# A change to a kernel

A Trainium2 kernel in raw Bass. Each change is traced through the code before it is run; then its result is given, and at the end why.

## The inputs

From the reference program:

~~~python
kernel_name = 'mk_conv_attn_hybrid_d2_conv_nchw512_r4_a742fb'
~~~

The reference program's inputs, by name, type and shape:

~~~text
x: float32 [4, 128, 16, 16]
L0_conv_gn_g: float32 [128]
L0_conv_gn_b: float32 [128]
L0_conv_pin_w: float32 [128, 128]
L0_conv_pin_b: float32 [128]
L0_conv_ln1_g: float32 [128]
L0_conv_ln1_b: float32 [128]
L0_conv_vproj_w: float32 [128, 128]
L0_conv_vproj_b: float32 [128]
L0_conv_mvp_w: float32 [128, 128]
L0_conv_mvp_b: float32 [128]
L0_conv_soff_w: float32 [128, 128]
L0_conv_soff_b: float32 [128]
L0_conv_attw_w: float32 [128, 64]
L0_conv_attw_b: float32 [64]
L0_conv_mop_w: float32 [128, 128]
L0_conv_mop_b: float32 [128]
L0_conv_dout_w: float32 [128, 128]
L0_conv_dout_b: float32 [128]
L0_conv_ln3_g: float32 [128]
L0_conv_ln3_b: float32 [128]
L0_conv_geglu_w: float32 [128, 1024]
L0_conv_geglu_b: float32 [1024]
L0_conv_dense_w: float32 [512, 128]
L0_conv_dense_b: float32 [128]
L0_conv_pout_w: float32 [128, 128]
L0_conv_pout_b: float32 [128]
L1_attn_wq: float32 [128, 128]
L1_attn_wk: float32 [128, 128]
L1_attn_wv: float32 [128, 128]
L1_attn_wproj: float32 [128, 128]
L1_ffn_gate_weight: float32 [16, 128]
L1_ffn_w1: float32 [16, 512, 128]
L1_ffn_w2: float32 [16, 128, 512]
~~~

## The kernel

This version passes the check below. Parts that the changes do not touch are left out, as marked.

~~~python
from contextlib import ExitStack
import concourse.bass as bass
from concourse import mybir
ALU = mybir.AluOpType
ACT = mybir.ActivationFunctionType
AX_X = mybir.AxisListType.X
F32 = mybir.dt.float32
BF16 = mybir.dt.bfloat16
F32R = mybir.dt.float32r
U32 = mybir.dt.uint32
I32 = mybir.dt.int32
P = 128
B, C, HW = 4, 128, 256
T = B * HW
TILES = T // P
HALF = T // 2
NH, DH, NP = 8, 16, 8
HP = NH * NP
GROUPS = 8
NK = 3
# ... lines 21 to 25 left out
E, TOPK, F = 16, 2, 512
FT = F // P
GE = 4
EPS = 1e-5
ROUND = 1.5 * 2 ** 23
def columns(**widths):
    at, where = 0, {}
    for name, n in widths.items():
# ... lines 34 to 40 stand in the diff
RAT, RTOTAL = columns(mvp_b=C, soff_b=2 * HP, attw_b=HP, pin_b=C, dout_b=C, pout_b=C)
def build(nc, x, weights, vectors, rows, w1_t, w2_t, out):
    with ExitStack() as ctx:
        def sb(name, shape, dt=F32):
            return ctx.enter_context(nc.sbuf_tensor(name, shape, dt))
        def sem(name):
            return ctx.enter_context(nc.semaphore(name))
        ps = ctx.enter_context(nc.psum_tensor("ps", [P, 8, 512], F32))
# ... lines 49 to 54 stand in the diff
        one_less_sq = sb("one_less_sq", [P, 1])
        expert_i = sb("expert_i", [P, E], I32)
# ... lines 57 to 60 left out
        one_c = sb("one_c", [P, 1])
        zero_c = sb("zero_c", [P, E])
        shift_c = sb("shift_c", [P, NK])
# ... lines 64 to 69 left out
        w_sb = sb("w_sb", [P, WTOTAL])
        v_sb = sb("v_sb", [P, VTOTAL])
        r_sb = sb("r_sb", [P, RTOTAL])
# ... lines 73 to 77 left out
        def W(name):
            a, b = WAT[name]
            return w_sb[:, a:b]
        def V(name, j=0):
            a, _ = VAT[name]
            return v_sb[:, a + j:a + j + 1]
        def R(name):
            a, b = RAT[name]
            return r_sb[:, a:b]
# ... lines 87 to 89 left out
        xn = sb("xn", [P, T])
        t0_k = tok("t0_k")
        nrm = tok("nrm")
        q_c = sb("q_c", [P, T])
        msda_c = xn
# ... lines 95 to 109 left out
        gn_g = sb("gn_g", [P, B, 2])
# ... lines 111 to 113 left out
        gn_shift = sb("gn_shift", [P, B])
        ln_st = sb("ln_st", [P, TILES, 6])
# ... lines 116 to 127 stand in the diff
        lmax = sb("lmax", [P, TILES * NH])
        lsum = sb("lsum", [P, TILES * NH])
        aw = sb("aw", [P, TILES * NH, NP])
        y_pos = sb("y_pos", [P, TILES, HP])
        y_half = sb("y_half", [P, TILES, HP])
        pair = sb("pair", [P, TILES, HP])
        pair_sq = sb("pair_sq", [P, TILES, HP])
        terms = sb("terms", [P, TILES, NH, 4, NP], BF16)
        y_rest = sb("y_rest", [P, TILES, HP])
# ... lines 137 to 143 stand in the diff
        val_p = [arena[:, hot_words + i * n_val // 2:hot_words + (i + 1) * n_val // 2].bitcast(BF16).rearrange(
            "r (b h k d) -> r b h k d", b=B, h=NH, k=NK) for i in range(PARTS)]
        at_r = hot_words + PARTS * n_val // 2
        val_r = arena[:, at_r:at_r + n_val].rearrange("r (b h k d) -> r b h k d", b=B, h=NH, k=NK)
# ... lines 148 to 172 left out
        chosen_t = pair[:, :, :].rearrange("e a b -> e (a b)").bitcast(BF16)
        gap = sb("gap", [P, TILES])
        e2 = sb("e2", [P, TILES])
        e2p = sb("e2p", [P, TILES])
# ... lines 177 to 183 stand in the diff
        z2_l = t0_k[:, :, :].rearrange("c t k -> c (t k)")
        silu_junk = y_half[:, :, :].bitcast(BF16).rearrange("f a b -> f (a b)")
        h_sum = sb("h_sum", [P, E, FT])
        h_mean = sb("h_mean", [P, 2, FT])
        h_col = sb("h_col", [P, 2, FT, E])
        y_mean = sb("y_mean", [E, P])
# ... lines 190 to 199 stand in the diff
        lns = {n: {k: sem(f"{n}_{k}") for k in ("var", "std", "rstd", "norm", "turned", "out")}
# ... lines 201 to 208 stand in the diff
            "msda_mm msda_c_ready out_mm t1_ready t1_mm t1_c_ready")
        gate_mm, lin_mm, gelu_ready, ff_ready, x1_mm, x1_ready = sems(
            "gate_mm lin_mm gelu_ready ff_ready x1_mm x1_ready")
        qk_mm, high_ready, qk_ready, v_mm, v_ready, v_zeroed, v_placed = sems(
            "qk_mm high_ready qk_ready v_mm v_ready v_zeroed v_placed")
        sc_mm, nmax_ready, nt_mm, nmax_t_ready, st_mm, prob_ready, pv_mm = sems(
# ... lines 215 to 220 left out
        z2_parted, w1h_ready, w1_parted, mb_mm, xm_ready, h_mm, h_used = sems(
            "z2_parted w1h_ready w1_parted mb_mm xm_ready h_mm h_used")
        hmean_ready, hcol_ready, y_mm, y_ready, moe_mm, y_out_ready = sems(
# ... lines 224 to 226 left out
        def four(t, h):
# ... lines 228 to 246 stand in the diff
            sp.dma_start(w2_sb, w2_t).then_inc(ld_w2, 16)
            with sp.Fori(0, E // 2 - 1) as i:
                for n in range(2):
                    sp.wait_ge(w1_parted, 2 * i + n + 1)
                    sp.dma_start(w1_sb[:, n, :], w1_t[bass.ds(2 * i + 2 + n, 1)].rearrange("e d f -> (e d) f")).then_inc(
# ... lines 252 to 258 left out
        def _(pool):
# ... lines 260 to 265 left out
            nc.gpsimd.affine_select(out=gm, in_=gm, compare_op=ALU.is_ge, fill=0.0, base=0,
                                    pattern=[[-per, GROUPS], [0, per]], channel_multiplier=1).then_inc(pool_step, 1)
            pool.wait_ge(pool_step, 3)
            nc.gpsimd.affine_select(out=gm, in_=gm, compare_op=ALU.is_ge, fill=0.0, base=per - 1,
                                    pattern=[[per, GROUPS], [0, per]], channel_multiplier=-1).then_inc(consts, 1)
            nc.gpsimd.affine_select(out=ident[:, :], in_=ident[:, :], compare_op=ALU.not_equal, fill=1.0,
                                    base=0, pattern=[[-1, P]], channel_multiplier=1).then_inc(consts, 1)
            nc.gpsimd.iota(row_i[:, :], pattern=[[0, 1]], base=0, channel_multiplier=1).then_inc(consts, 1)
# ... lines 274 to 280 stand in the diff
            for k, (op, fill) in enumerate([(ALU.is_equal, 0.0), (ALU.not_equal, 1.0), (ALU.not_equal, 1.0)]):
# ... lines 282 to 287 stand in the diff
                pool.wait_ge(v_zeroed, slot + 1)
                for i in range(4):
                    nc.gpsimd.memset(v_wide[:, slot, :, i::4, 32 * i + AD:32 * i + AD + 1], 1.0)
            def place_values(b, slot):
                for i in range(4):
                    ins = nc.gpsimd.tensor_tensor(
# ... lines 294 to 311 left out
            with pool.Fori(0, E // 2) as i:
                for n in range(2):
                    pool.wait_ge(ld_w1[n], 16 * i + 16)
                    pool.wait_ge(h_mm, 2 * FT * i + FT * n + FT)
                    nc.gpsimd.tensor_tensor(w1_h[:, n, :], w1_sb[:, n, :],
                                            one_c[:, 0:1].to_broadcast([P, F]), ALU.mult).then_inc(w1h_ready, 1)
                    pool.wait_ge(w1h_ready, 2 * i + n + 1)
# ... lines 319 to 324 stand in the diff
                for h in range(2):
                    act.wait_ge(s["var"], h + 1)
                    nc.scalar.activation(ln_std[:, 4 * h:4 * h + 4], ln_mv[:, 4 * h:4 * h + 4, 1], ACT.Sqrt,
                                         bias=eps_c[:, 0:1]).then_inc(s["std"], 1)
            def ln_out(s, bank, dst, gain=1.0, bias=0.0):
                for h in range(2):
                    act.wait_ge(s["turned"], 4 * (h + 1))
                    nc.scalar.activation(half(dst, h), ps[:, bank + h, :], ACT.Identity,
                                         scale=gain, bias=bias).then_inc(s["out"], 1)
# ... lines 334 to 373 stand in the diff
            ln_std_of(lns["ln3"])
            ln_out(lns["ln3"], 4, hn, V("ln3_g"), V("ln3_b"))
# ... lines 376 to 395 left out
            def exp_scores(b, h):
                act.wait_ge(st_mm, AH * b + h + 1)
                act.wait_ge(pv_mm, AH * b + h + 1)
                nc.scalar.activation(prob_t[:, h % 2, :], ps[:, 2 + h % 2, :], ACT.Exp).then_inc(prob_ready, 1)
            def attend(b, slot, last):
                for h in range(AH):
                    exp_scores(b, h)
                    if h in (0, 1) and not last:
                        for n in (2 * h, 2 * h + 1):
# ... lines 405 to 411 stand in the diff
                act.wait_ge(v_mm, 4 * (h + 1))
                nc.scalar.activation(v_k[:, 4 * h:4 * h + 4, :].rearrange("k t c -> k (t c)"), ps[:, 2 + h, :], ACT.Copy).then_inc(v_ready, 1)
            with act.Fori(0, B // 2 - 1) as i:
# ... lines 415 to 438 left out
        def _(dve):
            count = [0]
            def link(ins):
                count[0] += 1
                ins.then_inc(dve_step, 1)
                dve.wait_ge(dve_step, count[0])
            def ln_stats(s, src, h):
                for t in range(4 * h, 4 * h + 4):
                    ins = nc.vector.bn_stats(ln_st[:, t, :], src[:, t, :])
                link(ins)
                for t in range(4 * h, 4 * h + 4):
                    ins = nc.vector.bn_aggr(ln_mv[:, t, :], ln_st[:, t, :])
                ins.then_inc(s["var"], 1)
            def ln_apply(s, src):
                for h in range(2):
                    dve.wait_ge(s["std"], h + 1)
                    nc.vector.reciprocal(ln_rstd[:, 4 * h:4 * h + 4], ln_std[:, 4 * h:4 * h + 4]).then_inc(s["rstd"], 1)
                    dve.wait_ge(s["rstd"], h + 1)
                    dve.wait_ge(s["var"], h + 1)
                    for t in range(4 * h, 4 * h + 4):
                        nc.vector.tensor_scalar(nrm[:, t, :], src[:, t, :], ln_mv[:, t, 0:1], ln_rstd[:, t:t + 1],
                                                ALU.subtract, ALU.mult).then_inc(s["norm"], 1)
# ... lines 461 to 468 left out
            link(ins)
            for b in range(B):
                ins = nc.vector.bn_aggr(gn_mv[:, b, :], gn_st[:, b, :])
            link(ins)
# ... lines 473 to 484 stand in the diff
            for b in range(B):
# ... lines 486 to 508 stand in the diff
            for n, scale in enumerate((AD ** -0.5, 1.0)):
                low = row_group[:, n + 1:n + 2]
# ... lines 511 to 552 stand in the diff
            link(nc.vector.tensor_reduce(l3, logits, AX_X, ALU.max))
            nc.vector.tensor_tensor(a4, logits, l3.unsqueeze(3).to_broadcast([P, TILES, NH, NP]),
# ... lines 555 to 564 stand in the diff
            link(nc.vector.tensor_tensor(aw[:, :, :], aw[:, :, :],
# ... lines 566 to 575 stand in the diff
                    for c in range(2):
                        dve.wait_ge(g_ready, 4 * i + 2 * u + c + 1 + G_CREDIT)
                        dve.wait_ge(prod_free, 4 * i + 2 * u + c + 1)
                        g = ps[:, 4 + 2 * c:6 + 2 * c, 0:NP * NK * DH].rearrange("q b (n d) -> q b n d", d=DH)
                        w = wk3[:, 4 * c + u:4 * c + u + 3:2, bass.ds(i * NP, NP), :].rearrange("q b p k -> q b (p k)")
                        nc.vector.tensor_tensor(prod[:, c, :, :, :], g,
                                                w.unsqueeze(3).to_broadcast([P, 2, NP * NK, DH]),
                                                ALU.mult).then_inc(g_free, 1)
                    for c in range(2):
                        dve.wait_ge(g_free, 4 * i + 2 * u + c + 1 + FREE_CREDIT)
                        nc.vector.tensor_reduce(msda[:, 4 * c + u:4 * c + u + 3:2, bass.ds(i, 1), :].rearrange(
                                                    "q b h d -> q b (h d)"),
# ... lines 588 to 594 stand in the diff
                dve.wait_ge(t0_ready, 3 + h)
                nc.vector.tensor_tensor(t1_k[:, 4 * h:4 * h + 4, :], psum4(2 + h), t0_k[:, 4 * h:4 * h + 4, :],
                                        ALU.add).then_inc(t1_ready, 1)
# ... lines 598 to 633 left out
            def attend(b, slot, last):
# ... lines 635 to 643 left out
                dve.wait_ge(inv_ready, b + 1)
# ... lines 645 to 651 stand in the diff
                row_max(0, h)
            max_rows(0, 0)
            with dve.Fori(0, B // 2 - 1) as i:
# ... lines 655 to 670 left out
            nc.vector.tensor_tensor(gap[:, :], top[:, :, 1], top[:, :, 0], ALU.subtract).then_inc(gap_ready, 1)
            for t in range(TILES):
                ins = nc.vector.max_index(top_i[:, t, :], top[:, t, :], lg[:, t, :])
            link(ins)
            link(nc.vector.tensor_copy(top_f[:, :, :], top_i[:, :, 0:TOPK]))
            ex = expert_f[:, :].unsqueeze(1).to_broadcast([P, TILES, E])
# ... lines 677 to 683 stand in the diff
            nc.vector.memset(lmax[:, 0:1], 0.0).then_inc(h_mm, H_CREDIT)
            nc.vector.memset(lmax[:, 1:2], 0.0).then_inc(h_used, FREE_CREDIT)
# ... lines 686 to 736 left out
        def _(pe):
            def turn(s, bank):
                for t in range(TILES):
                    pe.wait_ge(s["norm"], t + 1)
                    nc.tensor.transpose(ps[:, bank + t // 4, P * (t % 4):P * (t % 4) + P], nrm[:, t, :],
                                        ident[:, :]).then_inc(s["turned"], 1)
            def tile_of(bank, t):
                return ps[:, bank + t // 4, P * (t % 4):P * (t % 4) + P]
# ... lines 745 to 789 stand in the diff
                for p in (2 * c, 2 * c + 1):
                    ins = nc.tensor.matmul(ps[:, 2 * (c % 2) + p % 2, :],
                                           sel[:, bass.ds(i % 4, 1), p, :].rearrange("k h j -> k (h j)"),
                                           terms_t[:, bass.ds(i // 4, 1), u * HALF:(u + 1) * HALF].rearrange(
                                               "k g q -> k (g q)"))
                ins.then_inc(dist_mm, 1)
            def gather(i, u, b):
# ... lines 797 to 800 left out
                for p in range(NP):
                    for s in range(PARTS):
                        rhs = val_p[s][:, b, bass.ds(i, 1), :, :].rearrange("r h k d -> r (h k d)")
                        ins = nc.tensor.matmul(ps[:, 4 + b, p * NK * DH:(p + 1) * NK * DH], hot[:, u, p, b, :], rhs,
                                               start=(s == 0), stop=(s == PARTS - 1))
                if b % 2:
                    ins.then_inc(g_ready, 1)
# ... lines 808 to 823 stand in the diff
            for t in range(TILES):
                nc.tensor.matmul(tile_of(2, t), q_c[:, t * P:(t + 1) * P], W("dout"), start=(t % 4 == 0), stop=False,
                                 skip_group_check=True)
            for t in range(TILES):
                if t == 0:
                    pe.wait_ge(prod_free, 4 * NH + FREE_CREDIT)
                nc.tensor.transpose(tile_of(0, t), msda[:, t, :, :].rearrange("q h d -> q (h d)"),
# ... lines 831 to 837 stand in the diff
                nc.tensor.transpose(tile_of(6, t), t1_k[:, t, :], ident[:, :]).then_inc(t1_mm, 1)
            turn(lns["ln3"], 4)
# ... lines 840 to 855 left out
                nc.tensor.matmul(tile_of(4, t), t1_c[:, cols], W("pout"), start=False, stop=False)
# ... lines 857 to 934 left out
            pe.wait_ge(lns["lna"]["out"], 2)
            for n in range(4):
# ... lines 937 to 943 stand in the diff
            pe.wait_ge(v_ready, 2)
# ... lines 945 to 959 left out
            for t in range(TILES):
                pe.wait_ge(x2_ready, t // 4 + 1)
                nc.tensor.transpose(tile_of(6, t), x2_k[:, t, :], ident[:, :]).then_inc(x2_mm, 1)
            for t in range(TILES):
                pe.wait_ge(lns["lnf"]["out"], t // 4 + 1)
# ... lines 965 to 971 stand in the diff
            pe.wait_ge(x2_c_ready, 2)
            for t in range(TILES):
                ins = nc.tensor.matmul(ps[:, 7, 0:E], ones_mean[:, :], chosen[:, t, :], start=(t == 0), stop=(t == TILES - 1))
# ... lines 975 to 1042 left out
    soff_b = L("soff_b").reshape(HP, 2).transpose(1, 0).reshape(2 * HP)
# ... lines 1044 to 1052 left out
        weights=np.concatenate([parts[n] for n in WAT], axis=1),
# ... lines 1054 to 1068 left out
~~~

## The check

Each version is built for the chip and then run in the instruction-level simulator with its race detector on. The run must end, and the outputs must be finite and agree with the reference within bounds. A version can fail by a data race, a semaphore race, a deadlock, NaN or inf, wrong values, a read of memory that it has not written, or a refusal by the build. The simulator fills memory that was never written with NaN and refuses most reads of bytes that still belong to an earlier tile. The race detector takes semaphore waits and drains, with what follows from them, as order. Queue order serves between TensorE's matmuls and transposes, except in the row-tile case below; on another engine it does not order a compute instruction's write after an earlier compute instruction's read, whatever the distance. It also counts as data races, when nothing orders them, two engines on one PSUM bank and 32-partition quadrant, reads included; two matmuls from different row tiles of one tiling mode into one bank and quadrant; and two Pool instructions in which different Q7 cores both read or both write the same 16 partitions, the cores being counted from each operand's start partition. A wait on an engine's compute instruction covers its earlier compute instructions. Most reads of SBUF or PSUM bytes last written under another tensor's name are refused, padding included.

## Change 1, to the kernel above

~~~diff
--- before.py
+++ after.py
@@ -34,7 +34,7 @@
         where[name] = (at, at + n)
         at += n
     return where, at
-WAT, WTOTAL = columns(pin=C, vprojT=C, mvp=C, soff=2 * HP, attw=HP, mopT=C, dout=C,
+WAT, WTOTAL = columns(pin=C, vprojT=C, mvp=C, mopT=C, dout=C, soff=2 * HP, attw=HP,
                       geglu=2 * GE * P, denseT=GE * P, pout=C, wq=AH * HROWS, wk=AH * HROWS, wv=C, wproj=C, gate=E)
 VAT, VTOTAL = columns(gn_g=1, gn_b=1, ln1_g=1, ln1_b=1, vproj_b=1, mop_b=1,
                       ln3_g=1, ln3_b=1, geglu_b=2 * GE, dense_b=1)
@@ -49,6 +49,7 @@
         ones_mean = sb("ones_mean", [P, P])
         ident = sb("ident", [P, P])
         ident_b = sb("ident_b", [P, P], BF16)
+        ident_less = sb("ident_less", [P, P])
         group_mean = sb("group_mean", [P, P])
         row_i = sb("row_i", [P, 1], I32)
         row_f = sb("row_f", [P, 1])
@@ -116,12 +117,13 @@
         ln_mv = sb("ln_mv", [P, TILES, 2])
         ln_std = sb("ln_std", [P, TILES])
         ln_rstd = sb("ln_rstd", [P, TILES])
-        w_val = sb("w_val", [P, P])
-        w_out = sb("w_out", [P, P])
+        fused = sb("fused", [P, 4, P])
+        w_val = fused[:, 0, :]
+        w_out = fused[:, 1, :]
         w_dp = sb("w_dp", [P, GE, P])
         bias_c = sb("bias_c", [P, 3, P])
-        b_val = sb("b_val", [P, P])
-        b_out = sb("b_out", [P, P])
+        b_val = fused[:, 2, :]
+        b_out = fused[:, 3, :]
         b_dp = sb("b_dp", [P, P])
         proj = sb("proj", [P, TILES, 3 * HP])
         hat_x = sb("hat_x", [P, TILES, HP])
@@ -137,7 +139,6 @@
         hat_y = sb("hat_y", [P, NK, TILES, HP])
         wk3 = sb("wk3", [P, TILES, HP, NK])
         terms_t = sb("terms_t", [P, 2, T], BF16)
-        val = sb("val", [P, B, NH, NK, DH])
         n_val = B * NH * NK * DH
         hot_words = 2 * NP * HALF // 2
         hot = arena[:, 0:hot_words].bitcast(BF16).rearrange("r (u p b q) -> r u p b q", u=2, p=NP, b=B)
@@ -177,7 +178,7 @@
         rw1 = sb("rw1", [P, TILES])
         rw2 = sb("rw2", [P, TILES])
         route = sb("route", [P, TILES, E])
-        route_t = val[0:E, :, :, :, :].rearrange("e b h k d -> e (b h k d)")[:, 0:T]
+        route_t = terms[0:E, :, :, :, :].rearrange("e t h c p -> e (t h c p)").bitcast(F32)
         cnt = sb("cnt", [P, E])
         inv_cnt = sb("inv_cnt", [P, E])
         z2_h = nrm[:, :, :].rearrange("c t k -> c (t k)")
@@ -190,10 +191,11 @@
         def sems(names):
             return [sem(n) for n in names.split()]
         ld_x = [sem(f"ld_x{b}") for b in range(B)]
-        ld_v, ld_r, ld_wa, ld_wb, ld_w2 = sems("ld_v ld_r ld_wa ld_wb ld_w2")
+        ld_v, ld_r, ld_wa, ld_wb, ld_wc, ld_w2 = sems("ld_v ld_r ld_wa ld_wb ld_wc ld_w2")
         ld_w1 = sems("ld_w1_even ld_w1_odd")
         stored, pool_step, dve_step, consts, sel_ready, dve_consts = sems(
             "stored pool_step dve_step consts sel_ready dve_consts")
+        bias_ready, = sems("bias_ready")
         gn_moments, gn_grouped, gn_varied, gn_stded, xn_ready = sems(
             "gn_moments gn_grouped gn_varied gn_stded xn_ready")
         pin_mm, t0_ready, fuse_mm, fuse_ready = sems("pin_mm t0_ready fuse_mm fuse_ready")
@@ -201,8 +203,8 @@
                for n in ("ln1", "ln3", "lna", "lnf")}
         proj_mm, proj_ready, val_mm, val_ready, val_p0, val_r1, val_p1 = sems(
             "proj_mm proj_ready val_mm val_ready val_p0 val_r1 val_p1")
-        logit_sub, logit_exp, x_abs, hat_x_ready, rest_ready, y_abs, hat_y_ready = sems(
-            "logit_sub logit_exp x_abs hat_x_ready rest_ready y_abs hat_y_ready")
+        y_halved, pair_ready, sq_ready, logit_sub, logit_exp, x_sided, hat_x_ready, rest_ready, y_sided, hat_y_ready = sems(
+            "y_halved pair_ready sq_ready logit_sub logit_exp x_sided hat_x_ready rest_ready y_sided hat_y_ready")
         terms_ready, terms_mm, terms_t_ready, wk3_ready = sems("terms_ready terms_mm terms_t_ready wk3_ready")
         dist_mm, hot_ready, g_ready, g_free, prod_free = sems("dist_mm hot_ready g_ready g_free prod_free")
         msda_mm, msda_c_ready, out_mm, t1_ready, t1_mm, t1_c_ready = sems(
@@ -228,19 +230,24 @@
             return t[:, 4 * h:4 * h + 4, :].rearrange("k t c -> k (t c)")
         def rows4(t):
             return t.unsqueeze(1).to_broadcast([P, 4, P])
+        def proj_ps(h):
+            return ps[:, 4 * h:4 * h + 2, :].rearrange("k a (t n) -> k (a t) n", t=2)[:, :, 0:3 * HP]
+        def val_ps(b):
+            return ps[:, (6, 7, 2, 3)[b], 0:NK * C]
         def psum4(bank):
             return ps[:, bank, :].rearrange("k (t c) -> k t c", t=4)
         HOT_CREDIT, G_CREDIT, FREE_CREDIT, H_CREDIT, Y_CREDIT, O_CREDIT = 2, 3, 2, 2 * FT, 2, 1
         block = ctx.enter_context(nc.Block())
         @block.sync
         def _(sp):
-            a = WAT["attw"][1]
+            a, b1 = WAT["mvp"][1], WAT["attw"][1]
             for b in range(B):
                 sp.dma_start(x_sb[:, b * HW:(b + 1) * HW], x[b]).then_inc(ld_x[b], 16)
             sp.dma_start(v_sb[:, :], vectors).then_inc(ld_v, 16)
             sp.dma_start(w_sb[:, 0:a], weights[:, 0:a]).then_inc(ld_wa, 16)
             sp.dma_start(r_sb[:, :], rows.to_broadcast([P, RTOTAL])).then_inc(ld_r, 16)
-            sp.dma_start(w_sb[:, a:], weights[:, a:]).then_inc(ld_wb, 16)
+            sp.dma_start(w_sb[:, a:b1], weights[:, a:b1]).then_inc(ld_wb, 16)
+            sp.dma_start(w_sb[:, b1:], weights[:, b1:]).then_inc(ld_wc, 16)
             for n in range(2):
                 sp.dma_start(w1_sb[:, n, :], w1_t[n]).then_inc(ld_w1[n], 16)
             sp.wait_ge(g_ready, 4 * NH + G_CREDIT)
@@ -274,7 +281,10 @@
             nc.gpsimd.iota(expert_i[:, :], pattern=[[1, E]], base=0, channel_multiplier=0).then_inc(consts, 1)
             nc.gpsimd.iota(own_i[:, :, :], pattern=[[1, E], [-1, E]], base=0, channel_multiplier=0).then_inc(consts, 1)
             nc.gpsimd.memset(terms[:, :, :, :, :], 0.0).then_inc(consts, 1)
-            nc.gpsimd.memset(val[:, :, :, :, :], 0.0).then_inc(consts, 1)
+            nc.gpsimd.affine_select(out=ident_less[:, :], in_=one_c[:, 0:1].to_broadcast([P, P]), compare_op=ALU.is_equal,
+                                    fill=0.0, base=0, pattern=[[-1, P]], channel_multiplier=1).then_inc(pool_step, 1)
+            pool.wait_ge(pool_step, 4)
+            nc.gpsimd.memset(ident_less[:, P - 1:P], 0.0).then_inc(consts, 1)
             s3 = sel[:, :, :, :].rearrange("k h p j -> k (h p) j")
             nc.gpsimd.iota(s3, pattern=[[0, 4 * NP], [-2, P]], base=0, channel_multiplier=0,
                            allow_small_or_imprecise_dtypes=True).then_inc(sel_ready, 1)
@@ -282,6 +292,19 @@
                 pool.wait_ge(sel_ready, k + 1)
                 nc.gpsimd.affine_select(out=sel[:, :, :, :], in_=sel[:, :, :, :], compare_op=op, fill=fill, base=-NP * k,
                                         pattern=[[-32, 4], [-1, NP], [0, P]], channel_multiplier=1).then_inc(sel_ready, 1)
+            def hat(out, at, k, spare, sided, ready, n):
+                nc.gpsimd.tensor_scalar(out, at, 1.0 - k, 1.0, ALU.add, ALU.min)
+                nc.gpsimd.tensor_scalar(spare, at, float(-k), 0.0, ALU.add, ALU.max).then_inc(sided, 1)
+                pool.wait_ge(sided, n + 1)
+                nc.gpsimd.tensor_tensor(out, out, spare, ALU.subtract).then_inc(ready, 1)
+            pool.wait_ge(proj_ready, 4)
+            hat(hat_x[:, :, :], proj[:, :, 0:HP], 0, hat_y[:, 0, :, :], x_sided, hat_x_ready, 0)
+            pool.wait_ge(hat_x_ready, 1)
+            pool.wait_ge(rest_ready, 1)
+            for k in range(NK):
+                hat(hat_y[:, k, :, :], y_rest[:, :, :], k, hat_y[:, k + 1, :, :] if k + 1 < NK else y_half[:, :, :],
+                    y_sided, hat_y_ready, k)
+                pool.wait_ge(hat_y_ready, k + 1)
             pool.wait_ge(x1_mm, TILES)
             for slot in range(2):
                 nc.gpsimd.memset(v_wide[:, slot, :, :, :], 0.0).then_inc(v_zeroed, 1)
@@ -319,6 +342,7 @@
                     nc.gpsimd.tensor_tensor(w1_l[:, n, :], w1_sb[:, n, :], w1_h[:, n, :].bitcast(F32),
                                             ALU.subtract).then_inc(w1_parted, 1)
         CONSTS = 7
+        VALUE_ORDER = (2, 3, 0, 1)
         @block.scalar
         def _(act):
             def ln_std_of(s):
@@ -334,40 +358,54 @@
             act.wait_ge(dve_consts, 1)
             act.wait_ge(gn_varied, 1)
             nc.scalar.activation(gn_std[:, :], gn_var[:, :], ACT.Sqrt, bias=eps_c[:, 0:1]).then_inc(gn_stded, 1)
+            for h in range(2):
+                act.wait_ge(pin_mm, 4 * (h + 1))
+                nc.scalar.activation(four(t0_k, h), ps[:, h, :], ACT.Copy).then_inc(t0_ready, 1)
             ln_std_of(lns["ln1"])
+            act.wait_ge(fuse_mm, 1)
+            nc.scalar.activation(fused[:, :, :].rearrange("c n k -> c (n k)"), ps[:, 4, :], ACT.Copy).then_inc(fuse_ready, 1)
+            act.wait_ge(fuse_mm, 2)
+            nc.scalar.activation(w_dp[:, :, :].rearrange("c n k -> c (n k)"), ps[:, 5, :], ACT.Copy).then_inc(fuse_ready, 1)
+            nc.scalar.activation(b_dp[:, :], ps[:, 6, 0:P], ACT.Copy).then_inc(fuse_ready, 1)
             act.wait_ge(ld_v, 16)
             ln_out(lns["ln1"], 2, q_c, V("ln1_g"), V("ln1_b"))
-            act.wait_ge(proj_ready, TILES)
-            nc.scalar.activation(hat_x[:, :, :], proj[:, :, 0:HP], ACT.Abs).then_inc(x_abs, 1)
-            act.wait_ge(x_abs, 1)
-            nc.scalar.activation(hat_x[:, :, :], hat_x[:, :, :], ACT.Relu, scale=-1.0, bias=1.0).then_inc(hat_x_ready, 1)
-            act.wait_ge(val_ready, B * NK)
-            nc.scalar.activation(val_p[0], val[:, :, :, :, :], ACT.Copy).then_inc(val_p0, 1)
+            for h in range(2):
+                act.wait_ge(proj_mm, 4 * (h + 1))
+                for j in range(2):
+                    t = 4 * h + 2 * j
+                    nc.scalar.activation(proj[:, t:t + 2, :], proj_ps(h)[:, 2 * j:2 * j + 2, :], ACT.Copy).then_inc(
+                        proj_ready, 1)
+            act.wait_ge(pair_ready, 1)
+            nc.scalar.activation(pair_sq[:, :, :], pair[:, :, :], ACT.Square).then_inc(sq_ready, 1)
+            def value_rows(s, b):
+                return s[:, b, :, :, :].rearrange("r h k d -> r k h d")
+            def first_part(n, b):
+                act.wait_ge(val_mm, n + 1)
+                nc.scalar.activation(value_rows(val_p[0], b), val_ps(b).rearrange("r (k h d) -> r k h d", k=NK, h=NH),
+                                     ACT.Copy).then_inc(val_p0, 1)
+            for n, b in enumerate(VALUE_ORDER[:3]):
+                first_part(n, b)
             for g in range(2):
                 act.wait_ge(terms_mm, TILES * (g + 1))
-                nc.scalar.activation(terms_t[:, g, :], ps[:, 3 + g, :].bitcast(BF16), ACT.Copy).then_inc(terms_t_ready, 1)
-            act.wait_ge(rest_ready, 1)
-            for k in range(NK):
-                nc.scalar.activation(hat_y[:, k, :, :], y_rest[:, :, :], ACT.Abs,
-                                     bias=shift_c[:, k:k + 1]).then_inc(y_abs, 1)
-            for k in range(NK):
-                act.wait_ge(y_abs, k + 1)
-                nc.scalar.activation(hat_y[:, k, :, :], hat_y[:, k, :, :], ACT.Relu,
-                                     scale=-1.0, bias=1.0).then_inc(hat_y_ready, 1)
-            act.wait_ge(val_r1, 1)
-            nc.scalar.activation(val_p[1], val_r, ACT.Copy).then_inc(val_p1, 1)
-            act.wait_ge(logit_sub, 1)
-            nc.scalar.activation(aw[:, :, :], aw[:, :, :], ACT.Exp).then_inc(logit_exp, 1)
-            def one_hots(i, u):
+                nc.scalar.activation(terms_t[:, g, :], ps[:, g, :].bitcast(BF16), ACT.Copy).then_inc(terms_t_ready, 1)
+            first_part(3, VALUE_ORDER[3])
+            def one_hots(i, u, which=range(NP // 2)):
                 act.wait_ge(g_ready, 4 * i + 2 * u + 1)
-                for c in range(NP // 2):
+                for c in which:
                     act.wait_ge(dist_mm, 8 * i + 4 * u + c + 1)
                     nc.scalar.activation(hot[:, u, 2 * c:2 * c + 2, :, :],
                                          ps[:, 2 * (c % 2):2 * (c % 2) + 2, :].rearrange("r p (b q) -> r p b q", b=B),
                                          ACT.Relu, scale=-1.0, bias=one_less_sq[:, 0:1]).then_inc(hot_ready, 1)
-            with act.Fori(0, NH) as i:
-                for u in range(2):
-                    one_hots(i, u)
+            one_hots(0, 0, range(0, 2))
+            act.wait_ge(val_r1, B)
+            nc.scalar.activation(val_p[1], val_r, ACT.Copy).then_inc(val_p1, 1)
+            one_hots(0, 0, range(2, 4))
+            act.wait_ge(logit_sub, 1)
+            nc.scalar.activation(aw[:, :, :], aw[:, :, :], ACT.Exp).then_inc(logit_exp, 1)
+            with act.Fori(0, NH - 1) as i:
+                one_hots(i, 1)
+                one_hots(i + 1, 0)
+            one_hots(NH - 1, 1)
             for h in range(2):
                 act.wait_ge(msda_mm, 4 * (h + 1))
                 nc.scalar.activation(half(msda_c, h), ps[:, h, :], ACT.Copy).then_inc(msda_c_ready, 1)
@@ -405,7 +443,7 @@
                             high_parts(b + 1, 1 - slot, n)
                 act.wait_ge(pv_mm, AH * b + AH + FREE_CREDIT)
                 nc.scalar.activation(o_raw, ps[:, 4, :], ACT.Copy).then_inc(o_raw_ready, 1)
-            act.wait_ge(dve_consts, 6)
+            act.wait_ge(dve_consts, 2)
             for n in range(4):
                 high_parts(0, 0, n)
             for h in range(2):
@@ -473,12 +511,16 @@
             link(nc.vector.tensor_tensor(gn_sq[:, :], gn_mv[:, :, 0], gn_mv[:, :, 0], ALU.mult))
             nc.vector.tensor_tensor(gn_mv[:, :, 1], gn_mv[:, :, 1], gn_sq[:, :], ALU.add).then_inc(gn_moments, 1)
             dve.wait_ge(gn_grouped, 1)
-            link(nc.vector.tensor_copy(gn_g[:, :, :], ps[:, 0, 0:2 * B].rearrange("c (b m) -> c b m", b=B)))
+            link(nc.vector.tensor_copy(gn_g[:, :, :], ps[:, 7, 0:2 * B].rearrange("c (b m) -> c b m", b=B)))
             link(nc.vector.tensor_tensor(gn_sq[:, :], gn_g[:, :, 0], gn_g[:, :, 0], ALU.mult))
             nc.vector.tensor_tensor(gn_var[:, :], gn_g[:, :, 1], gn_sq[:, :], ALU.subtract).then_inc(gn_varied, 1)
+            dve.wait_ge(ld_v, 16)
+            dve.wait_ge(dve_consts, 1)
+            for n, name in enumerate(("vproj_b", "mop_b", "dense_b")):
+                nc.vector.tensor_scalar(bias_c[:, n, :], ones_mean[:, :], float(P), V(name),
+                                        ALU.mult, ALU.mult).then_inc(bias_ready, 1)
             dve.wait_ge(gn_stded, 1)
             link(nc.vector.reciprocal(gn_std[:, :], gn_std[:, :]))
-            dve.wait_ge(ld_v, 16)
             link(nc.vector.tensor_scalar(gn_scale[:, :], gn_std[:, :], V("gn_g"), None, ALU.mult))
             link(nc.vector.tensor_tensor(gn_sq[:, :], gn_g[:, :, 0], gn_scale[:, :], ALU.mult))
             link(nc.vector.tensor_scalar(gn_shift[:, :], gn_sq[:, :], -1.0, V("gn_b"), ALU.mult, ALU.add))
@@ -486,23 +528,13 @@
                 cols = slice(b * HW, (b + 1) * HW)
                 nc.vector.tensor_scalar(xn[:, cols], x_sb[:, cols], gn_scale[:, b:b + 1], gn_shift[:, b:b + 1],
                                         ALU.mult, ALU.add).then_inc(xn_ready, 1)
-            for n, name in enumerate(("vproj_b", "mop_b", "dense_b")):
-                nc.vector.tensor_scalar(bias_c[:, n, :], ones_mean[:, :], float(P), V(name),
-                                        ALU.mult, ALU.mult).then_inc(dve_consts, 1)
-            dve.wait_ge(ld_r, 16)
-            for h in range(2):
-                dve.wait_ge(pin_mm, 4 * (h + 1))
-                nc.vector.tensor_tensor(t0_k[:, 4 * h:4 * h + 4, :], psum4(h), rows4(R("pin_b")), ALU.add).then_inc(t0_ready, 1)
-                dve.wait_ge(t0_ready, h + 1)
-                ln_stats(lns["ln1"], t0_k, h)
             dve.wait_ge(consts, CONSTS)
             nc.vector.tensor_copy(ident_b[:, :], ident[:, :])
             nc.vector.tensor_copy(expert_f[:, :], expert_i[:, :])
             nc.vector.tensor_scalar(own_f[:, :, :], own_i[:, :, :], 0.0, None, ALU.is_equal)
             link(nc.vector.tensor_copy(row_f[:, :], row_i[:, :]))
             link(nc.vector.tensor_tensor(one_less_sq[:, :], row_f[:, :], row_f[:, :], ALU.mult))
-            nc.vector.tensor_scalar(one_less_sq[:, :], one_less_sq[:, :], -1.0, 1.0, ALU.mult, ALU.add).then_inc(dve_consts, 1)
-            ln_apply(lns["ln1"], t0_k)
+            nc.vector.tensor_scalar(one_less_sq[:, :], one_less_sq[:, :], -1.0, 1.0, ALU.mult, ALU.add)
             link(nc.vector.tensor_reduce(row_groups[:, :, :], ident[:, :].rearrange("p (u g i) -> p u g i", u=2, g=4),
                                          AX_X, ALU.add))
             link(nc.vector.tensor_tensor(row_group[:, :], row_groups[:, 0, :], row_groups[:, 1, :], ALU.add))
@@ -511,42 +543,41 @@
                 nc.vector.tensor_scalar(raw_by[:, n:n + 1], low, scale, None, ALU.mult)
                 nc.vector.tensor_scalar(high_by[:, n:n + 1], low, -2.0 * scale, scale, ALU.mult, ALU.add)
             nc.vector.tensor_copy(pick[:, :], ident[0:AH, 0:AH]).then_inc(dve_consts, 1)
-            dve.wait_ge(fuse_mm, 1)
-            nc.vector.tensor_copy(w_val[:, :], ps[:, 4, 0:128]).then_inc(fuse_ready, 1)
-            nc.vector.tensor_copy(w_out[:, :], ps[:, 4, 128:256]).then_inc(fuse_ready, 1)
-            nc.vector.tensor_tensor(b_val[:, :], ps[:, 4, 256:384], R("mvp_b"), ALU.add).then_inc(fuse_ready, 1)
-            nc.vector.tensor_tensor(b_out[:, :], ps[:, 4, 384:512], R("dout_b"), ALU.add).then_inc(fuse_ready, 1)
-            nc.vector.tensor_copy(w_dp[:, :, :], psum4(5)).then_inc(fuse_ready, 1)
-            nc.vector.tensor_tensor(b_dp[:, :], ps[:, 6, 0:128], R("pout_b"), ALU.add).then_inc(fuse_ready, 1)
-            for t in range(TILES):
-                dve.wait_ge(proj_mm, 2 * (t // 2) + 2)
-                nc.vector.tensor_tensor(proj[:, t, :], ps[:, 4 + t // 2, 256 * (t % 2):256 * (t % 2) + 3 * HP],
-                                        r_sb[:, RAT["soff_b"][0]:RAT["attw_b"][1]], ALU.add).then_inc(proj_ready, 1)
-            dve.wait_ge(proj_ready, TILES)
-            link(nc.vector.tensor_scalar(y_half[:, :, :], proj[:, :, HP:2 * HP], 0.5, (HW - 3) / 4, ALU.mult, ALU.add))
+            nc.vector.memset(gap[:, 0:1], 0.0).then_inc(hot_ready, HOT_CREDIT)
+            nc.vector.memset(gap[:, 1:2], 0.0).then_inc(g_ready, G_CREDIT)
+            nc.vector.memset(gap[:, 2:3], 0.0).then_inc(g_free, FREE_CREDIT)
+            nc.vector.memset(gap[:, 3:4], 0.0).then_inc(prod_free, FREE_CREDIT)
+            for h in range(2):
+                dve.wait_ge(pin_mm, 4 * (h + 1))
+                ln_stats(lns["ln1"], ps[:, 0:2, :].rearrange("k a (t c) -> k (a t) c", c=C), h)
+            dve.wait_ge(t0_ready, 2)
+            ln_apply(lns["ln1"], t0_k)
+            for h in range(2):
+                tiles = slice(4 * h, 4 * h + 4)
+                dve.wait_ge(proj_mm, 4 * (h + 1))
+                nc.vector.tensor_scalar(y_half[:, tiles, :], proj_ps(h)[:, :, HP:2 * HP], 0.5, (HW - 3) / 4,
+                                        ALU.mult, ALU.add).then_inc(y_halved, 1)
+            dve.wait_ge(y_halved, 2)
             link(nc.vector.tensor_scalar(y_half[:, :, :], y_half[:, :, :], 0.0, float(HW // 2 - 1), ALU.max, ALU.min))
-            link(nc.vector.tensor_scalar(pair[:, :, :], y_half[:, :, :], ROUND, -ROUND, ALU.add, ALU.add))
+            nc.vector.tensor_scalar(pair[:, :, :], y_half[:, :, :], ROUND, -ROUND, ALU.add, ALU.add).then_inc(pair_ready, 1)
             def by_head(t):
                 return t[:, :, :].rearrange("q t (h p) -> q t h p", p=NP)
-            link(nc.vector.tensor_tensor(pair_sq[:, :, :], pair[:, :, :], pair[:, :, :], ALU.mult))
+            dve.wait_ge(pair_ready, 1)
+            link(nc.vector.tensor_tensor(terms[:, :, :, 1, :], by_head(pair), by_head(pair), ALU.mult))
             nc.vector.tensor_copy(terms[:, :, :, 0, :], by_head(pair))
-            link(nc.vector.tensor_copy(terms[:, :, :, 1, :], by_head(pair_sq)))
+            dve.wait_ge(sq_ready, 1)
             nc.vector.tensor_tensor(terms[:, :, :, 2, :], by_head(pair_sq), terms[:, :, :, 1, :],
                                     ALU.subtract).then_inc(terms_ready, 1)
-            for n in range(B * NK):
-                b, k = n // NK, n % NK
-                rows_k = P if k < 2 else P - 1
-                dve.wait_ge(val_mm, 4 * (n // 4) + 4)
-                nc.vector.tensor_tensor(val[0:rows_k, b, :, k, :],
-                                        ps[0:rows_k, n // 4, 128 * (n % 4):128 * (n % 4) + 128].rearrange(
-                                            "p (h d) -> p h d", h=NH),
-                                        b_val[0:rows_k, :].rearrange("p (h d) -> p h d", h=NH),
-                                        ALU.add).then_inc(val_ready, 1)
+            dve.wait_ge(proj_ready, 4)
             link(nc.vector.tensor_scalar(y_pos[:, :, :], proj[:, :, HP:2 * HP], 1.0, (HW - 1) / 2, ALU.mult, ALU.add))
             nc.vector.scalar_tensor_tensor(out=y_rest[:, :, :], in0=pair[:, :, :], scalar=-2.0, in1=y_pos[:, :, :],
                                            op0=ALU.mult, op1=ALU.add).then_inc(rest_ready, 1)
-            dve.wait_ge(val_p0, 1)
-            nc.vector.tensor_tensor(val_r, val[:, :, :, :, :], val_p[0], ALU.subtract).then_inc(val_r1, 1)
+            for n, b in enumerate(VALUE_ORDER):
+                dve.wait_ge(val_p0, n + 1)
+                nc.vector.tensor_tensor(val_r[:, b, :, :, :].rearrange("r h k d -> r k h d"),
+                                        val_ps(b).rearrange("r (k h d) -> r k h d", k=NK, h=NH),
+                                        val_p[0][:, b, :, :, :].rearrange("r h k d -> r k h d"),
+                                        ALU.subtract).then_inc(val_r1, 1)
             logits = proj[:, :, 2 * HP:].rearrange("q t (h p) -> q t h p", p=NP)
             l3 = lmax[:, :].rearrange("q (t h) -> q t h", h=NH)
             a4 = aw[:, :, :].rearrange("q (t h) p -> q t h p", h=NH)
@@ -555,10 +586,6 @@
                                     ALU.subtract).then_inc(logit_sub, 1)
             dve.wait_ge(val_p1, 1)
             nc.vector.tensor_tensor(val_p[2], val_r, val_p[1], ALU.subtract).then_inc(val_p1, 1)
-            nc.vector.memset(gap[:, 0:1], 0.0).then_inc(hot_ready, HOT_CREDIT)
-            nc.vector.memset(gap[:, 1:2], 0.0).then_inc(g_ready, G_CREDIT)
-            nc.vector.memset(gap[:, 2:3], 0.0).then_inc(g_free, FREE_CREDIT)
-            nc.vector.memset(gap[:, 3:4], 0.0).then_inc(prod_free, FREE_CREDIT)
             dve.wait_ge(logit_exp, 1)
             link(nc.vector.tensor_reduce(lsum[:, :], aw[:, :, :], AX_X, ALU.add))
             link(nc.vector.reciprocal(lsum[:, :], lsum[:, :]))
@@ -566,10 +593,12 @@
                                          lsum[:, :].unsqueeze(2).to_broadcast([P, TILES * NH, NP]), ALU.mult))
             dve.wait_ge(hat_x_ready, 1)
             flat = aw[:, :, :].rearrange("q (t h) p -> q t (h p)", h=NH)
-            link(nc.vector.tensor_tensor(hat_x[:, :, :], hat_x[:, :, :], flat, ALU.mult))
+            link(nc.vector.scalar_tensor_tensor(out=hat_x[:, :, :], in0=hat_x[:, :, :], scalar=0.0, in1=flat,
+                                                op0=ALU.max, op1=ALU.mult))
             for k in range(NK):
                 dve.wait_ge(hat_y_ready, k + 1)
-                nc.vector.tensor_tensor(wk3[:, :, :, k], hat_x[:, :, :], hat_y[:, k, :, :], ALU.mult).then_inc(wk3_ready, 1)
+                nc.vector.scalar_tensor_tensor(out=wk3[:, :, :, k], in0=hat_y[:, k, :, :], scalar=0.0, in1=hat_x[:, :, :],
+                                               op0=ALU.max, op1=ALU.mult).then_inc(wk3_ready, 1)
             dve.wait_ge(wk3_ready, NK)
             with dve.Fori(0, NH) as i:
                 for u in range(2):
@@ -588,7 +617,7 @@
                                                 prod[:, c, :, :, :].rearrange("q b n d -> q b d n"),
                                                 AX_X, ALU.add).then_inc(prod_free, 1)
             for h in range(2):
-                nc.vector.tensor_tensor(t0_k[:, 4 * h:4 * h + 4, :], t0_k[:, 4 * h:4 * h + 4, :], rows4(b_out[:, :]),
+                nc.vector.tensor_tensor(t0_k[:, 4 * h:4 * h + 4, :], t0_k[:, 4 * h:4 * h + 4, :], rows4(b_out),
                                         ALU.add).then_inc(t0_ready, 1)
             for h in range(2):
                 dve.wait_ge(out_mm, 4 * (h + 1))
@@ -645,7 +674,7 @@
                 nc.vector.tensor_tensor(o_tok[:, bass.ds(2 * b, 2), :, :], o_ps[:, :, :, 0:AD],
                                         inv_sum[:, :, :].unsqueeze(3).to_broadcast([P, 2, AH, AD]),
                                         ALU.mult).then_inc(o_ready, 1)
-            dve.wait_ge(dve_consts, 6)
+            dve.wait_ge(dve_consts, 2)
             for n in range(4):
                 parts(0, 0, n)
             for h in range(AH):
@@ -677,7 +706,7 @@
             nc.vector.tensor_tensor(oh1[:, :, :], ex, top_f[:, :, 0:1].to_broadcast([P, TILES, E]), ALU.is_equal)
             link(nc.vector.tensor_tensor(oh2[:, :, :], ex, top_f[:, :, 1:2].to_broadcast([P, TILES, E]), ALU.is_equal))
             link(nc.vector.tensor_tensor(chosen[:, :, :], oh1[:, :, :], oh2[:, :, :], ALU.add))
-            dve.wait_ge(pool_step, 4)
+            dve.wait_ge(pool_step, 5)
             nc.vector.tensor_copy(chosen_b[:, :, 0:E], chosen[:, :, :]).then_inc(route_ready, 1)
             dve.wait_ge(rt_mm, TILES)
             nc.vector.tensor_copy(chosen_t[:, :], ps[:, 5, :].bitcast(BF16)).then_inc(route_t_ready, 1)
@@ -745,45 +774,72 @@
             pe.wait_ge(dve_consts, 1)
             pe.wait_ge(consts, CONSTS)
             pe.wait_ge(gn_moments, 1)
-            nc.tensor.matmul(ps[:, 0, 0:2 * B], group_mean[:, :],
+            nc.tensor.matmul(ps[:, 7, 0:2 * B], group_mean[:, :],
                              gn_mv[:, :, :].rearrange("c b m -> c (b m)")).then_inc(gn_grouped, 1)
+            pe.wait_ge(ld_r, 16)
+            for h in range(2):
+                nc.tensor.matmul(ps[:, h, :], ident[:, :], rows4(R("pin_b")), start=True, stop=False, skip_group_check=True)
             pe.wait_ge(ld_wa, 16)
             pe.wait_ge(ld_wb, 16)
             nc.tensor.matmul(ps[:, 4, 0:128], W("vprojT"), W("mvp"))
             nc.tensor.matmul(ps[:, 4, 128:256], W("mopT"), W("dout"))
+            pe.wait_ge(bias_ready, 3)
+            for n, (w, b) in enumerate((("mvp", "mvp_b"), ("dout", "dout_b"))):
+                o = ps[:, 4, 256 + n * P:256 + (n + 1) * P]
+                nc.tensor.matmul(o, bias_c[:, n, :], W(w), start=True, stop=False)
+                ins = nc.tensor.matmul(o, ident[:, :], R(b), start=False, stop=True)
+            ins.then_inc(fuse_mm, 1)
+            for t in range(TILES):
+                pe.wait_ge(xn_ready, t // 2 + 1)
+                nc.tensor.matmul(tile_of(0, t), xn[:, t * P:(t + 1) * P], W("pin"), start=False, stop=True,
+                                 skip_group_check=True).then_inc(pin_mm, 1)
+            pe.wait_ge(ld_wc, 16)
             for j in range(GE):
                 nc.tensor.matmul(ps[:, 5, j * P:(j + 1) * P], W("denseT")[:, j * P:(j + 1) * P], W("pout"))
-            for t in range(TILES):
-                pe.wait_ge(xn_ready, t // 2 + 1)
-                nc.tensor.matmul(tile_of(0, t), xn[:, t * P:(t + 1) * P], W("pin")).then_inc(pin_mm, 1)
-            pe.wait_ge(dve_consts, 4)
-            nc.tensor.matmul(ps[:, 4, 256:384], bias_c[:, 0, :], W("mvp"))
-            nc.tensor.matmul(ps[:, 4, 384:512], bias_c[:, 1, :], W("dout"))
-            nc.tensor.matmul(ps[:, 6, 0:128], bias_c[:, 2, :], W("pout")).then_inc(fuse_mm, 1)
+            nc.tensor.matmul(ps[:, 6, 0:P], bias_c[:, 2, :], W("pout"), start=True, stop=False)
+            nc.tensor.matmul(ps[:, 6, 0:P], ident[:, :], R("pout_b"), start=False, stop=True).then_inc(fuse_mm, 1)
+            soff_attw = w_sb[:, WAT["soff"][0]:WAT["attw"][1]]
+            r_proj = r_sb[:, RAT["soff_b"][0]:RAT["attw_b"][1]].unsqueeze(1).to_broadcast([P, 2, 3 * HP])
+            def proj_bias(h):
+                for j in range(2):
+                    nc.tensor.matmul(proj_ps(h)[:, 2 * j:2 * j + 2, :], ident[:, :], r_proj, start=True, stop=False,
+                                     skip_group_check=True)
+            pe.wait_ge(t0_ready, 2)
+            pe.wait_ge(lns["ln1"]["var"], 2)
+            proj_bias(0)
             turn(lns["ln1"], 2)
-            pe.wait_ge(fuse_ready, 6)
-            soff_attw = w_sb[:, WAT["soff"][0]:WAT["attw"][1]]
+            pe.wait_ge(fuse_ready, 2)
+            proj_bias(1)
             for t in range(TILES):
                 pe.wait_ge(lns["ln1"]["out"], t // (TILES // 2) + 1)
-                nc.tensor.matmul(ps[:, 4 + t // 2, 256 * (t % 2):256 * (t % 2) + 3 * HP], q_c[:, t * P:(t + 1) * P],
-                                 soff_attw).then_inc(proj_mm, 1)
-            for n in range(B * NK):
-                b, k = n // NK, n % NK
-                rows_k = P if k < 2 else P - 1
-                first = b * HW + k
-                nc.tensor.matmul(ps[0:rows_k, n // 4, 128 * (n % 4):128 * (n % 4) + 128],
-                                 q_c[:, first:first + 2 * rows_k - 1:2], w_val[:, :]).then_inc(val_mm, 1)
+                nc.tensor.matmul(proj_ps(t // 4)[:, t % 4, :], q_c[:, t * P:(t + 1) * P], soff_attw,
+                                 start=False, stop=True, skip_group_check=True).then_inc(proj_mm, 1)
+            def values(b):
+                o = val_ps(b).rearrange("r (k c) -> r k c", k=NK)
+                nc.tensor.matmul(o[:, 0:2, :], ident[:, :], b_val.unsqueeze(1).to_broadcast([P, 2, P]),
+                                 start=True, stop=False, skip_group_check=True)
+                nc.tensor.matmul(o[:, 2, :], ident_less[:, :], b_val, start=False, stop=False, skip_group_check=True)
+                for k in range(NK):
+                    rows_k = P if k < 2 else P - 1
+                    first = b * HW + k
+                    ins = nc.tensor.matmul(o[0:rows_k, k, :], q_c[:, first:first + 2 * rows_k - 1:2], w_val,
+                                           start=False, stop=True, skip_group_check=True)
+                ins.then_inc(val_mm, 1)
+            pe.wait_ge(fuse_ready, 3)
+            for b in VALUE_ORDER[:3]:
+                values(b)
             pe.wait_ge(terms_ready, 1)
-            pe.wait_ge(dve_consts, 5)
+            pe.wait_ge(proj_ready, 4)
+            pe.wait_ge(dve_consts, 2)
             for g in range(2):
                 for n in range(TILES):
                     t = 2 * (n % B) + n // B
-                    nc.tensor.transpose(ps[:, 3 + g, 64 * n:64 * n + 64].bitcast(BF16),
+                    nc.tensor.transpose(ps[:, g, 64 * n:64 * n + 64].bitcast(BF16),
                                         terms[:, t, 4 * g:4 * g + 4, :, :].rearrange("q h c p -> q (h c p)"),
                                         ident_b[:, :]).then_inc(terms_mm, 1)
+            values(VALUE_ORDER[3])
             pe.wait_ge(terms_t_ready, 2)
             pe.wait_ge(sel_ready, 4)
-            pe.wait_ge(val_ready, B * NK)
             pe.wait_ge(g_ready, G_CREDIT)
             def distances(i, u, c):
                 pe.wait_ge(hot_ready, 8 * i + 4 * u + c + 1)
@@ -808,16 +864,16 @@
             def sample(i, last):
                 for c in range(NP // 2):
                     distances(i, 1, c)
-                    if c == 0 and isinstance(i, int) and i == 0:
-                        pe.wait_ge(val_p1, 2)
                     gather(i, 0, c)
                 for c in range(NP // 2):
                     if not last:
                         distances(i + 1, 0, c)
                     gather(i, 1, c)
+            for c in range(NP // 2):
+                if c == 1:
+                    pe.wait_ge(val_r1, 2)
+                distances(0, 0, c)
             pe.wait_ge(val_p1, 2)
-            for c in range(NP // 2):
-                distances(0, 0, c)
             with pe.Fori(0, NH - 1) as i:
                 sample(i, False)
             sample(NH - 1, True)
@@ -831,7 +887,7 @@
                                     ident[:, :]).then_inc(msda_mm, 1)
             for t in range(TILES):
                 pe.wait_ge(msda_c_ready, t // 4 + 1)
-                nc.tensor.matmul(tile_of(2, t), msda_c[:, t * P:(t + 1) * P], w_out[:, :], start=False, stop=True,
+                nc.tensor.matmul(tile_of(2, t), msda_c[:, t * P:(t + 1) * P], w_out, start=False, stop=True,
                                  skip_group_check=True).then_inc(out_mm, 1)
             for t in range(TILES):
                 pe.wait_ge(t1_ready, t // 4 + 1)
@@ -937,7 +993,7 @@
                 project(0, n)
             for t in range(TILES):
                 nc.tensor.matmul(tile_of(2, t), z1[:, t * P:(t + 1) * P], W("wv")).then_inc(v_mm, 1)
-            pe.wait_ge(dve_consts, 6)
+            pe.wait_ge(dve_consts, 2)
             for h in range(AH):
                 scores(0, 0, h)
             turn_max(0)
@@ -965,7 +1021,7 @@
                 ins = nc.tensor.matmul(ps[:, 4, t * E:(t + 1) * E], z2[:, t * P:(t + 1) * P], W("gate"))
             ins.then_inc(lg_mm, 1)
             pe.wait_ge(route_ready, 1)
-            pe.wait_ge(pool_step, 4)
+            pe.wait_ge(pool_step, 5)
             for t in range(TILES):
                 nc.tensor.transpose(ps[:, 5, 64 * t:64 * t + 64].bitcast(BF16), chosen_b[:, t, :],
                                     ident_b[:, :]).then_inc(rt_mm, 1)
~~~

### Trace

1. The diff in order.
 - WAT is reordered and `w_sb` now loads in three pieces (`ld_wa`, `ld_wb`, `ld_wc`).
 - `ident_less` is added. `fused` replaces `w_val`, `w_out`, `b_val`, `b_out`.
 - `val` goes; `route_t` moves onto `terms`.
 - Besides `ld_wc`, the new semaphores are `bias_ready`, `y_halved`, `pair_ready`, `sq_ready`, `x_sided`, `y_sided`.
 - Pool builds `ident_less` and computes the hats. `pool_step` waits for the later pad go from 4 to 5.
 - ACT copies `t0_k`, `fused`, `w_dp`, `b_dp`, `proj`, squares `pair`, copies value parts, and splits `one_hots`.
 - DVE takes LN1 statistics and `y_half` from PSUM, and moves the credits earlier.
 - PE adds biases by identity matmuls: `pin` in banks 0-1, fusion in 4-6, projections in 0, 1, 4, 5, values in 6, 7, 2, 3, terms in 0-1. `dve_consts` totals become 2.

2. Weights. `a = WAT["mvp"][1]` covers pin, vprojT, mvp. The second piece runs from mopT to attw, and the third starts at geglu. PE waits `ld_wa` and `ld_wb` before `W("mopT")`, and `ld_wc` before `W("denseT")`. The range from `WAT["soff"][0]` to `WAT["attw"][1]` is 192 adjacent columns. Closed.

3. Does row 127 of the third value tap still come out zero? The affine select makes an identity, `pool.wait_ge(pool_step, 4)` orders the memset of column 127 after it, and that memset's `consts` increment is the seventh that `CONSTS = 7` counts. In `values(b)`, the first matmul (start) clears the bank's bits and writes 256 columns. The second, with `ident_less`, finds clear bits in columns 256 to 383 and overwrites, with 0 in row 127. The `rows_k = 127` product then adds to rows 0-126 only. This agrees with the Trainium skill's PSUM page on bits cleared per bank and quadrant. Who writes `one_c` before the select is in left-out lines, so nothing is concluded there.

4. Pool hats. For k=0 the result is min(y+1,1) - max(y,0), which is 1-|y|; `scalar_tensor_tensor` with max 0 clips it later. Slots: `hat_x` uses spare `hat_y[0]`, and `pool.wait_ge(hat_x_ready, 1)` precedes its reuse. k=0 uses spare `hat_y[1]`, k=1 uses `hat_y[2]`, k=2 uses `y_half`. Each trip waits `hat_y_ready` k+1. DVE's last read of `y_half` is the `pair` instruction, before `rest_ready`, which Pool awaits. Every operand is in SBUF, so GpSimd may take them.

5. `route_t`: `terms` holds 8*8*4*8 = 2048 bf16 per partition, 1024 fp32, equal to T. PE's reads of `terms` precede routing by the whole attention chain. The size is right.

6. Does the sampling start-up hang or overwrite? Values in order 2, 3, 0, 1 use banks 2, 3, 6, 7. `distances(0,0,0)` writes banks 0, 1 after `terms_t_ready` 2. Trip c=1 writes 2, 3 after `val_r1` 2, meaning b=2 and b=3 were read by DVE and, through `val_p0`, by ACT. c=2 needs `hot_ready` 3: credit 2 plus one-hot 0. c=3 needs 4. ACT then waits `val_r1` 4, which DVE reaches after `val_p0` 4, issued earlier by ACT. `one_hots(0,0,range(2,4))` needs `dist_mm` 3 and 4, which depend on one-hots 0 and 1 only. Gathers use banks 4-7 after `val_p1` 2. In the loop, trip i=3 runs (3,1) then (4,0), and the tail runs (7,1). The wait for (4,0) is `g_ready` 17; credit 3 plus 4*3 plus 2 for (3,0) gives 17. It is satisfiable and protects `hot[:, 0]`.

7. Bank reuse by PE. `proj_bias(0)` starts on banks 0, 1 after `t0_ready` 2 and `var` 2, so both readers are finished. `proj_bias(1)` follows `fuse_ready` 2. Bank 6 follows `fuse_ready` 3. Terms transposes follow `terms_ready` and `proj_ready` 4. PE against each reader is covered.

8. That leaves reader against reader. Two engines now consume the `pin` result. ACT:
 `act.wait_ge(pin_mm, 4 * (h + 1))` then `nc.scalar.activation(four(t0_k, h), ps[:, h, :], ACT.Copy)`.
 DVE:
 `dve.wait_ge(pin_mm, 4 * (h + 1))` then `ln_stats(lns["ln1"], ps[:, 0:2, :]...)`, whose `bn_stats` reads `src[:, t, :]`.
 For h=0, ACT reads bank 0 over all 128 partitions and DVE reads tiles 0-3 of bank 0 over the same partitions. For h=1 both read bank 1. Does a wait separate them? DVE's `dve.wait_ge(t0_ready, 2)` stands after both `ln_stats` calls. ACT's waits on `s["var"]` are in `ln_std_of`, after both copies. Earlier links (`gn_varied`, `gn_stded`, `xn_ready`) all precede `pin_mm`. Nothing orders the two reads. The PSUM page of the Trainium skill states that reads against reads on one bank and quadrant collide, and the check counts the pair as a race.

9. Does the same happen with projections? ACT waits `proj_mm` 4 and copies `proj_ps(0)[:, 0:2]` and `[:, 2:4]` (banks 0, 1). DVE waits `proj_mm` 4 and reads `proj_ps(0)[:, :, HP:2 * HP]`, also banks 0, 1. For h=1 both take banks 4, 5 at `proj_mm` 8. DVE's `proj_ready` wait comes much later, and ACT's next wait on DVE, `pair_ready`, follows its copies. This is a second unordered pair. By contrast, the value readers are ordered: DVE waits `val_p0` n+1 before reading the same bank. While DVE reads b=2 in bank 2, ACT may read another bank.

10. Other places. `fused` is written once by ACT from bank 4 and its views share one tensor. `bias_c` is awaited through `bias_ready` 3. `one_less_sq` is covered by PE's `dve_consts` 2, since `pick` comes later on DVE. `val_r` subtraction has one PSUM input. No deadlock or value error shows.

11. Weighing: the arithmetic and the semaphore counts hold, while steps 8 and 9 leave ACT and DVE reading the same banks with no order on any schedule. The earliest is bank 0 after `pin_mm` 4. The forecast is a data race by PSUM bank conflict.

Verdict before the run: it fails with a data race (chance of passing: 4 in 100).

### Result

The version failed with a data race.

~~~text
PsumBankConflict: PSUM bank conflict (core 0): Activation READ(ps) and the earlier DVE READ(ps) both use PSUM bank 0, partitions 0-31, and nothing orders them: the earlier instruction is DVE instruction #51 and engine Activation is only synchronized with DVE instructions through #28.
Prior Instruction I-751 : DVE BNStats out=[dt.float32@ln_st_set+18:[[48, 128], [1, 6]]] in=[dt.float32@ps_set+384:[[4096, 128], [1, 128]]]  update:S[dve_step]++1
Current Instruction I-236 : ACT Activation wait:S[pin_mm]>=4 out=[dt.float32@t0_k_set:[[1024, 128], [1, 512]]] in=[dt.float32@ps_set:[[4096, 128], [1, 512]], 0, 1, 0] func=ActivationFunctionType.Copy  update:S[t0_ready]++1
~~~

## Trying a fix

Step 8 found this: I-751, DVE `bn_stats`, and I-236, ACT's copy to `t0_k`, both read bank 0 under `pin_mm` alone. Step 9's `y_half` pair is the same slip. A repair must order DVE after ACT at both places, through existing semaphores.

~~~diff
--- before.py
+++ after.py
@@ -549,5 +549,5 @@
             nc.vector.memset(gap[:, 3:4], 0.0).then_inc(prod_free, FREE_CREDIT)
             for h in range(2):
-                dve.wait_ge(pin_mm, 4 * (h + 1))
+                dve.wait_ge(t0_ready, h + 1)
                 ln_stats(lns["ln1"], ps[:, 0:2, :].rearrange("k a (t c) -> k (a t) c", c=C), h)
             dve.wait_ge(t0_ready, 2)
@@ -555,5 +555,5 @@
             for h in range(2):
                 tiles = slice(4 * h, 4 * h + 4)
-                dve.wait_ge(proj_mm, 4 * (h + 1))
+                dve.wait_ge(proj_ready, 2 * (h + 1))
                 nc.vector.tensor_scalar(y_half[:, tiles, :], proj_ps(h)[:, :, HP:2 * HP], 0.5, (HW - 3) / 4,
                                         ALU.mult, ALU.add).then_inc(y_halved, 1)
~~~

ACT raises `t0_ready` once per bank and `proj_ready` twice per half, so the new thresholds place each DVE read after ACT's copies of the same banks. Both waits follow the matmuls through ACT. ACT makes those copies before it waits for `var` or `pair_ready`, so no cycle forms. The printed value readers are already ordered. The remaining risk is a later fault in the Pool hats, the moved credits or left-out lines. Chance of passing: 84 in 100.

The patched version passed the check.

The run confirms that the two waits together pass the check; the patched version was not run on a chip. This is a cure: DVE reads each bank after ACT. The sentence that a repair must order DVE after ACT is too strict: the rule asks for an order between the two readers in either direction. Of ACT's copies, those to `t0_k` come before its wait for `var`; those to `proj` come after that wait and before the one for `pair_ready`. No cycle forms, since `var` depends only on the `t0_k` copies. It gives up the overlap of both reads of one half, and `dve.wait_ge(t0_ready, 2)` now adds nothing. Behind the same waits DVE could instead read `t0_k` and `proj` in SBUF. The `proj_ready` hunk was not tested alone.

## Why change 1 failed

The rule is in the check: two engines on one PSUM bank and quadrant need an order, reads included. The Trainium skill's PSUM page agrees: a ScalarE read with a VectorE read there raises `PSUM_COLLISION` and mostly returns wrong data. A chip would be exposed whenever the reads overlap. Before the change DVE alone read the `pin` and projection results in PSUM; the statistics read `t0_k` in SBUF.

The trace in hindsight. The forecast was right, and step 8 decided it. The failing run stopped at that conflict, so it does not confirm step 9; the patched version orders that pair too, through `proj_ready`. The pass also settles, for the check, the questions closed in steps 3 to 7 and 10, and the order behind `one_c`, whose writer step 3 left to omitted lines.

To carry over. When a second engine starts reading a PSUM bank that another engine also reads, even in other columns, check for an order between the two readers, direct or through other waits, on each bank and quadrant. A shared wait on the matmul orders neither against the other.
